# A change to a kernel

A Trainium2 kernel in raw Bass. Each change is traced through the code before it is run; then its result is given, and at the end why.

## The inputs

From the reference program:

~~~python
kernel_name = 'mk_flamingo_gated_d1_seqx_r8_1b50e6'
~~~

The reference program's inputs, by name, type and shape:

~~~text
x: float32 [32, 64, 256]
ctx_2048: float32 [32, 64, 256]
mask_BxSx4224_bf0: bool [32, 64, 528]
g_xattn: float32 [1]
g_ffn: float32 [1]
L0_xattn_wq: float32 [256, 256]
L0_xattn_wk: float32 [256, 256]
L0_xattn_wv: float32 [256, 256]
L0_xattn_wo: float32 [256, 256]
L0_ffn_gate_w: float32 [8, 256]
L0_ffn_expert_fc1: float32 [8, 176, 256]
L0_ffn_expert_fc2: float32 [8, 176, 256]
L0_ffn_expert_proj: float32 [8, 256, 176]
L0_ffn_shared_fc1: float32 [704, 256]
L0_ffn_shared_fc2: float32 [704, 256]
L0_ffn_shared_proj: float32 [256, 704]
L0_ffn_shared_gate_w: float32 [1, 256]
~~~

## The kernel

This version passes the check below. Parts that the changes do not touch are left out, as marked.

~~~python
from contextlib import ExitStack
import concourse.bass as bass
from concourse import mybir
P = 128
N_TOK, D = 2048, 256
KD = D // P
SEQ = 64
CH = 512
N_CH = N_TOK // CH
TPC = CH // P
N_T = N_TOK // P
N_E, TOP = 8, 2
F_E = 176
F_TAIL = F_E - P
DUP = 64
TAIL_K = DUP + F_TAIL
F_S = 704
S_FULL = F_S // P
S_REST = F_S - S_FULL * P
S_BLK = S_FULL + 1
PIECE_AT = ((0, 2), (0, 4), (1, 3), (1, 4), (1, 5), (2, 1), (2, 1), (2, 2), (2, 3), (2, 4))
TABLE_AT = ((1, 0), (1, 1), (1, 2))
PADS_AT = 4
EPS = 1e-5
# ... lines 25 to 30 stand in the diff
VOID = N_E * CAP
WA_W = 4 * KD * D
SFC_BLKS = 2 * S_FULL + 1
SFC_W = KD * SFC_BLKS * P
SW_W = SFC_W + S_BLK * D
SW_TAIL = KD * KD * CH
SW_HEAD = SW_W - SW_TAIL
SW_PIECE = SW_HEAD // (N_CH - 1)
SW_PIECES = N_CH + 1
EFC_W = N_E * KD * 2 * F_E
EPJ_W = N_E * 2 * D
E_PER_CH = 5
E_PIECES = 2 * E_PER_CH
E_PIECE = 973
EW_W = E_PIECES * E_PIECE
assert EW_W >= EFC_W + EPJ_W and SW_PIECE * (N_CH - 1) == SW_HEAD and SW_TAIL == 2048
C_ID = 0
C_HALF = C_ID + P
C_EPS = C_HALF + TPC
C_NEG = C_EPS + TPC
C_TOK = C_NEG + TPC
C_DUM = C_TOK + TOP * N_T
C_W = C_DUM + SLOT_TILES
R_IOTA = 0
R_THR = R_IOTA + N_E * TPC
R_SCAN = R_THR + N_E * N_T
R_ONES = R_SCAN + N_E * (TPC + 1)
R_BASE = R_ONES + N_E
R_TRI = R_BASE + N_E
R_TILE = R_TRI + 2 * P
R_ROW = R_TILE + SLOT_TILES * N_E
# ... lines 62 to 68 left out
I32 = mybir.dt.int32
ALU = mybir.AluOpType
ACT = mybir.ActivationFunctionType
AX_X = mybir.AxisListType.X
def ds(start, size):
    return slice(start, start + size) if isinstance(start, int) else bass.ds(start, size)
NEW, OLD = 0, 1
THREE = ((0, 0), (0, 1), (1, 0))
def ring(base, j, depth=2):
    return base + max(0, j - depth + 1)
def build(nc, x, ctx_t, wa, sw, ew, rw, gates, consts, rconsts, out):
    with ExitStack() as stack:
        def sb(name, shape, dt):
            return stack.enter_context(nc.sbuf_tensor(name, shape, dt))
        def sem(name):
            return stack.enter_context(nc.semaphore(name))
        xs_d = nc.dram_tensor("xs_d", [VOID + P, ROW], F32, kind="Internal").ap()
        y2_d = nc.dram_tensor("y2_d", [TOP * N_TOK + SLOTS, D], F32, kind="Internal").ap()
        y2_t = y2_d[0:TOP * N_TOK, :].rearrange("(i c p j) d -> i c p j d", i=TOP, c=N_CH, j=TPC)
        out_t = out.rearrange("(t p) d -> t p d", p=P)
        out_c = out.rearrange("(c j p) d -> c p j d", j=TPC, p=P)
        EW = [sb(f"ew_{s}", [P, EW_W], F32R) for s in ("hi", "lo")]
        SW = [sb(f"sw_{s}", [P, SW_W], F32R) for s in ("hi", "lo")]
        XT = [sb(f"xt_{s}", [P, N_CH, KD, CH], F32R) for s in ("hi", "lo")]
        SH = [sb(f"sh_{s}", [P, 2, CH], F32R) for s in ("hi", "lo")]
        RW = sb("router", [P, KD, RW_COLS], F32R)
        WA = [e[:, 0:2048].rearrange("p (w k n) -> p w k n", w=4, k=KD) for e in EW]
        WVO = [e[:, 2048:2560].rearrange("p (k n) -> p k n", k=KD) for e in EW]
        KC = [[e.rearrange("p (m j x n) -> p m j x n", m=KD, j=TPC, x=2) for e in half]
              for half in ([e[:, 2560:4608] for e in EW], [s[:, SW_HEAD:SW_W] for s in SW])]
        QT = [[e[:, 4608:5632].rearrange("p (m n) -> p m n", m=KD) for e in EW], SH]
# ... lines 100 to 105 stand in the diff
        SPJ = [s[:, SFC_W:SW_W].rearrange("p (b n) -> p b n", b=S_BLK) for s in SW]
        EXT = [t[:, 0, :, :].rearrange("p k (r n) -> p r k n", r=4) for t in XT]
        EHT = [t[:, 1, :, :].rearrange("p k (r n) -> p r k n", r=4) for t in XT]
        XN = sb("xn2_all", [P, N_T, ROW], F32)
        ST = sb("weight_stage", [P, 2, 1024], F32)
        STF_ALL = ST[:].rearrange("p r n -> p (r n)")
        STF = STF_ALL[:, 0:SW_PIECE]
        WK = sb("work", [P, 6400], F32)
        C = sb("consts_sb", [P, C_W], F32)
        RWF = sb("router_f", [P, KD, RW_COLS], F32)
        G = sb("gates_sb", [P, 2], F32)
        TG = sb("tanh_gates", [P, 2], F32)
        XA = WK[:, 0:1024].rearrange("p (j n) -> p j n", j=TPC)
        XB = WK[:, 1024:2048].rearrange("p (j n) -> p j n", j=TPC)
        CR = WK[:, 2048:3072].rearrange("p (k n) -> p k n", k=KD)
        LGT = WK[0:RW_ROWS, 4096:4608]
        PR = WK[:, 4608:5120].rearrange("p (r x s n) -> p r x s n", r=2, x=2, s=2)
        RT = WK[:, 3072:3072 + 9 * N_E * TPC].rearrange("p (i n) -> p i n", i=9)
        SX = WK[:, 3360:3360 + N_E * (TPC + 1)].rearrange("p (e j) -> p e j", e=N_E)
        CUM = WK[:, 3400:3400 + N_E * (TPC + 1)].rearrange("p (e j) -> p e j", e=N_E)
        RS = WK[:, 3440:3504].rearrange("p (i n) -> p i n", i=8)
        ROWS = WK[0:1, 3504:3696]
        KEEP = WK[:, 3704:3704 + N_E * (TPC + 1)]
        RC = WK[:, 5120:5120 + R_W]
        V8 = WK[:, 6072:6200].rearrange("p (t e) -> p t e", e=N_E)
        I8 = WK[:, 6200:6328].bitcast(U32).rearrange("p (t e) -> p t e", e=N_E)
        STH = WK[:, 0:1024].rearrange("p (r n) -> p r n", r=2)
        SHF = WK[:, 1024:2048].rearrange("p (r n) -> p r n", r=2)
        SX2 = WK[:, 2048:3072].rearrange("p (j n) -> p j n", j=TPC)
        EY = WK[:, 3072:4096].rearrange("p (r n) -> p r n", r=4)
        EX = WK[:, 4096:4096 + 4 * ROW].rearrange("p (r n) -> p r n", r=4)
        ETH = WK[:, 5184:5536].rearrange("p (r n) -> p r n", r=2)
        EH = WK[:, 5536:6048].rearrange("p (r n) -> p r n", r=2)
        Y2 = [EW[0][:, i * N_T * D:(i + 1) * N_T * D].bitcast(F32).rearrange("p (t n) -> p t n", n=D) for i in range(TOP)]
# ... lines 140 to 144 left out
        mv1 = sb("ln1_mean_var", [P, TPC, 2], F32)
        rs1 = sb("ln1_rstd", [P, TPC], F32)
        nb1 = sb("ln1_bias", [P, TPC], F32)
        st2 = sb("ln2_stats", [P, TPC, 6], F32)
        mv2 = sb("ln2_mean_var", [P, TPC, 2], F32)
        rs2 = sb("ln2_rstd", [P, TPC], F32)
        nb2 = sb("ln2_bias", [P, TPC], F32)
        nmx = sb("neg_max", [P, 2], F32)
        den = sb("softmax_sum", [P, TPC], F32)
        rden = sb("softmax_scale", [P, TPC], F32)
        LG = sb("logits", [P, N_T, N_E + 1], F32)
        PADROW = sb("pad_row", [P, ROW], F32)
        POS = sb("slot_of_pair", [P, TOP, N_T], U32)
        GS = sb("shared_gate", [P, N_T], F32)
        EIDF = sb("expert_of_tile_f", [1, SLOT_TILES + 1], F32)
        EID = sb("expert_of_tile", [1, SLOT_TILES + 1], I32)
        ROF = sb("row_of_tile_f", [1, SLOT_TILES + 1], F32)
        ROFI = sb("row_of_tile", [1, SLOT_TILES + 1], I32)
        ENDI = sb("end_of_expert", [1, N_E], I32)
        MASK = WK[0:1, 4096:4096 + SLOT_TILES * N_E].rearrange("p (i e) -> p i e", e=N_E)
        PROD = WK[0:1, 4608:4608 + SLOT_TILES * N_E].rearrange("p (i e) -> p i e", e=N_E)
        B = [stack.enter_context(nc.psum_tensor(f"bank{i}", [P, 512], F32)) for i in range(8)]
        ident = C[:, C_ID:C_ID + P]
        d_const, d_rw, d_ct, d_rc = map(sem, ("d_const", "d_rw", "d_ct", "d_rc"))
        d_sw, d_x2 = map(sem, ("d_sw", "d_x2"))
        d_wa, d_ew = ([sem(f"d_{n}{i}") for i in range(3)] for n in ("wa", "ew"))
        d_zero, d_z, d_out = map(sem, ("d_zero", "d_z", "d_out"))
        d_sc = [sem(f"d_scatter{c}") for c in range(N_CH)]
        d_x = [sem(f"d_xin{c}") for c in range(N_CH)]
        d_pad, d_x2_end, p_end, d_x0 = map(sem, ("d_pad", "d_x2_end", "p_end", "d_x0_second"))
        d_ex = [sem(f"d_ex{i}") for i in range(4)]
# ... lines 176 to 182 stand in the diff
        p_vo, a_wvo, v_wvo = map(sem, ("p_wvo", "a_wvo", "v_wvo"))
        p_xt, p_qk, p_v, p_sc, p_pt, p_av, p_x2t, p_rt, p_lg = map(
            sem, ("p_xt", "p_qk", "p_v", "p_sc", "p_pt", "p_av", "p_x2t", "p_rt", "p_lg"))
        a_xt, a_ct, a_qk, a_v, a_exp, a_pt, a_x2t, a_lg = map(
            sem, ("a_xt", "a_ct", "a_qk", "a_v", "a_exp", "a_pt", "a_x2t", "a_lg"))
        v_st1, v_mv1, v_xn, v_xt, v_qk, v_v, v_mx, v_pt = map(
            sem, ("v_st1", "v_mv1", "v_xn", "v_xt", "v_qk", "v_v", "v_mx", "v_pt"))
        v_rd, v_x2, v_st2, v_mv2, v_x2t, v_lg = map(
            sem, ("v_rd", "v_x2", "v_st2", "v_mv2", "v_x2t", "v_lg"))
        g_var1, g_rs1, g_var2, g_rs2, g_ct = map(sem, ("g_var1", "g_rs1", "g_var2", "g_rs2", "g_ct"))
        v_keep, a_xn, a_xn2, g_pw1, g_pw2 = map(sem, ("v_keep", "a_xn", "a_xn2", "g_pow1", "g_pow2"))
        v_r, v_sh, a_r, a_gs, v_oh, p_r, v_pos, v_eid = map(
            sem, ("v_route", "v_shift", "a_route", "a_gate", "v_onehot", "p_route", "v_pos", "v_eid"))
        p_fc, p_pj, a_th, a_hh, v_h, v_hl, v_z = map(
            sem, ("p_fc", "p_pj", "a_th", "a_hh", "v_h", "v_hl", "v_z"))
        e_xx, e_fc, e_hx, e_pj = map(sem, ("e_xx", "e_fc", "e_hx", "e_pj"))
        e_xh, e_th, e_hh, e_y = map(sem, ("e_xh", "e_th", "e_hh", "e_y"))
        e_xl, e_h, e_hl = map(sem, ("e_xl", "e_h", "e_hl"))
        v_c2, g_c2 = map(sem, ("v_c2", "g_c2"))
        block = stack.enter_context(nc.Block())
        LAST = N_CH - 1
        LAST_FIRST = (LAST,) + tuple(range(LAST))
        E_STEPS = SLOT_TILES + 2
        def e_steps(step):
            for s in range(E_STEPS):
                step(s, s % 4, s // 4)
        def live(s, back):
            return 0 <= s - back < SLOT_TILES
        def rows_bank(t):
            return B[2 + t] if t < 2 else B[t % 2]
        def first_bank(c, p):
# ... lines 214 to 224 left out
        def _(sp):
# ... lines 226 to 229 left out
            def load_ctx(c):
                sp.wait_ge(a_ct, c)
                sp.wait_ge(g_ct, c)
# ... lines 233 to 277 left out
            def store_sums(s):
                sp.wait_ge(v_z, 4 * s + 4 if s < PRE - 1 else 4 * s + 2)
                if s == PRE - 1:
                    sp.wait_ge(a_z, 2)
# ... lines 282 to 338 left out
        def _(pe):
            def chain(dst, pairs, waits=()):
                for n, (a, b) in enumerate(pairs):
                    for at, semaphore, count in waits:
# ... lines 343 to 346 left out
            def transposed(bank, tiles, done):
                for n, src in enumerate(tiles):
                    for k in range(KD):
                        o = k * 2 * P + n * P
                        last = nc.tensor.transpose(bank[:, o:o + P], src[:, k * P:(k + 1) * P], ident)
                last.then_inc(done, 1)
            def first_norm(c, p):
                if c > 1:
                    pe.wait_ge(v_pt, 4 * c - 5 + p)
                elif c == 1:
                    pe.wait_ge(v_qk, 3 + p)
                if c == 0:
                    pe.wait_ge(v_xn, 2 * p + 2)
                else:
                    pe.wait_ge(a_xn, 4 * c - 4 + 2 * p + 2)
                transposed(first_bank(c, p), [XA[:, 2 * p + n, :] for n in range(2)], p_xt)
            def project(c, i):
                w, m = i // 2, i % 2
                if c == 0:
                    bank, waits = B[(2, 3, 6, 7)[i]], []
                else:
                    bank, waits = B[3], [(0, v_qk, 4 * c + i)]
                order = [(k, a, b) for k in range(KD) for a, b in THREE]
                if c == 0:
                    order = [(k, a, b) for a, b in ((0, 0), (1, 0), (0, 1)) for k in range(KD)]
                if i == 0:
                    waits = waits + [(0, a_xt, 2 * c + 2), (4 if c == 0 else 1, v_xt, 2 * c + 2)]
                if c == 0 and m == 0:
                    waits = waits + [(0, wa_hi, w + 1), (2, wa_lo, w + 1)]
                last = chain(bank[:],
                             [(WA[a][:, w, k, m * P:(m + 1) * P], XNT[c % 2][b][:, k, :]) for k, a, b in order],
                             waits)
                last.then_inc(p_qk, 1)
            def scores(c, j):
# ... lines 381 to 392 stand in the diff
                for x, (src, w) in enumerate((([xnt[a][:, :, j * P:(j + 1) * P] for a in range(2)], WVO),
                                              ([keys[a][:, :, j, OLD, :] for a in range(2)], [w[:, 3] for w in WA]))):
                    last = chain(B[2][:, x * D:(x + 1) * D],
                                 [(src[a][:, k, :], w[b][:, k, :]) for k in range(KD) for a, b in THREE],
                                 [(0, v_v, 4 * c + j)] if x == 0 else ())
                last.then_inc(p_v, 1)
            def probs_t(c, j):
                pe.wait_ge(a_exp, 4 * c + j + 1)
                if j == 0:
                    if c == 0:
                        pe.wait_ge(v_xt, 2)
                    elif c < LAST:
                        pe.wait_ge(v_xt, 2 * c + 3)
                    else:
                        pe.wait_ge(v_pt, 4 * c - 1)
                elif j == 1:
                    if c > 0:
                        pe.wait_ge(v_x2t, 2 * c - 1)
                    else:
                        pe.wait_ge(v_wvo, 1)
                elif j == 2:
                    if c > 0:
                        pe.wait_ge(v_x2t, 2 * c)
                    else:
                        pe.wait_ge(v_pt, 1)
                else:
                    pe.wait_ge(v_pt, 4 * c + 2)
                for x in range(2):
                    last = nc.tensor.transpose(B[j % 2][:, x * P:(x + 1) * P],
                                               PR[:, j % 2, x, :, :].rearrange("p s n -> p (s n)"), ident)
                last.then_inc(p_pt, 1)
            def attend(c, j):
                waits = [(0, a_pt, 4 * c + j + 1), (0, v_x2, 4 * c + j - 1),
                         (1, v_v, 4 * c + j + 1), (2, v_pt, 4 * c + j + 1)]
                if j < 2 and c == 0:
                    waits = waits + [(0, v_xt, 3 + j)]
                if j >= 2 and c > 0:
                    waits = waits + [(0, a_lg, c) if j == 2 else (0, v_lg, c)]
                last = chain(B[6 + j % 2][:, 0:D],
                             [(PT[a][:, j % 2, x, :], VO[b][:, j, x, :]) for x in range(2) for a, b in THREE], waits)
                last.then_inc(p_av, 1)
            def second_norm(c, p):
                pe.wait_ge(a_xn2, 4 * c + 2 * p + 2)
                if c == LAST:
                    pe.wait_ge(a_exp, 4 * N_CH)
# ... lines 438 to 444 left out
            def router(c):
                waits = [(0, v_x2t, 2 * c + 2), (0, rw_lo, 1), (0, v_x2, 4 * min(c + 1, LAST) + (1 if c < LAST else 4))]
                last = chain(B[6][0:RW_COLS, :],
                             [(RW[:, k, :], XT[b][:, c, k, :]) for k in range(KD) for b in range(2)], waits)
# ... lines 449 to 458 left out
            def route(c):
                bank, o = (B[1], 0) if c == LAST else (B[7], D) if c == LAST - 1 else (B[4], 0)
# ... lines 461 to 468 left out
                else:
                    pe.wait_ge(a_exp, 4 * (c + 2) + 3)
                nc.tensor.matmul(bank[:, o:o + N_E * TPC], RC[:, R_TRI:R_TRI + P], SX[:, :, 1:TPC + 1], start=True, stop=False)
                last = nc.tensor.matmul(bank[:, o:o + N_E * TPC], RC[:, R_TRI + P:R_TRI + 2 * P], CUM[:, :, 0:TPC],
                                        start=False, stop=True)
                if c == LAST:
                    last = nc.tensor.matmul(bank[:, o + N_E * TPC:o + N_E * (TPC + 1)], RC[:, R_TRI + P:R_TRI + 2 * P],
# ... lines 476 to 480 left out
            def fc(s, j, halves=(0, 1)):
                for i in halves[:2 if full_at(s, j) else 1]:
                    last = chain(B[pair(s, j) + i][:],
                                 [(SFC[a][:, k, 2 * block_at(s, j) + i, :], XT[b][:, s, k, :]) for k in range(KD) for a, b in THREE],
# ... lines 485 to 495 left out
            for m in range(KD):
                last = chain(B[1][:, m * D:(m + 1) * D],
                             [(WA[a][:, 2, k, m * P:(m + 1) * P], WA[b][:, 3, k, :]) for k in range(KD) for a, b in THREE],
# ... lines 499 to 577 left out
            def pj(s, j):
                full, w_at = full_at(s, j), block_at(s, j)
                if full:
                    parts = [(SH[a][:, j % 2, :], SPJ[b][:, w_at, :]) for a, b in THREE]
                else:
                    parts = [(SH[0][:, j % 2, :], SPJ[b][:, w_at, :]) for b in range(2)]
                for t in range(TPC):
# ... lines 585 to 599 left out
                    if (s, j) == (PRE - 1, S_FULL) and t < TPC - 1:
                        last.then_inc(p_pre, 1)
# ... lines 602 to 650 left out
            def up(s, u, fcs=None):
                fcs = fcs or upper(s, u)
                last = chain(B[2 + u % 2][:, 0:2 * F_E],
                             [(EXT[a][:, u % 2, k, :], fcs[k][b]) for k in range(KD) for a, b in THREE],
                             [(0, e_xl, s + 1)])
                last.then_inc(e_fc, 1)
            def e_step(s, u, m):
# ... lines 658 to 674 left out
                if s in (2, 3):
                    pe.wait_ge(a_z, s - 1)
# ... lines 677 to 685 left out
                if pjs:
                    last = chain(B[6 + u % 2][:, 0:D],
                                 [(EHT[a][:, u % 2, 0, :], pjs[0][b]) for a, b in THREE]
# ... lines 689 to 706 left out
        def _(act):
# ... lines 708 to 724 left out
                at_least(act, p_v, 4 * c - 4)
                copy(KC[c % 2][0][:, :, :, OLD, :], CR[:].rearrange("p k (j n) -> p k j n", j=TPC)).then_inc(a_ct, 1)
            def first_hi(c, p):
                act.wait_ge(p_xt, 2 * c + p + 1)
                at_least(act, p_v, 4 * c - 4)
                copy(XNT[c % 2][0][:, :, p * 2 * P:(p + 1) * 2 * P], first_bank(c, p)[:].rearrange("p (k n) -> p k n", k=KD)).then_inc(a_xt, 1)
            def first_apply(c, tiles=range(TPC)):
                act.wait_ge(g_rs1, c + 2)
                act.wait_ge(p_xt, 2 * c)
                for j in tiles:
                    nc.scalar.activation(XA[:, j, :], XNR[:, c * TPC + j, :], ACT.Identity, bias=nb1[:, j:j + 1], scale=rs1[:, j:j + 1]).then_inc(a_xn, 1)
            def second_apply(c, p):
                act.wait_ge(g_rs2, 2 * c + p + 1)
                for j in (2 * p, 2 * p + 1):
                    nc.scalar.activation(XNR[:, c * TPC + j, :], XB[:, j, :], ACT.Identity, bias=nb2[:, j:j + 1],
                                         scale=rs2[:, j:j + 1]).then_inc(a_xn2, 1)
            def project_hi(c, i):
                bank = B[(2, 3, 6, 7)[i]] if c == 0 else B[3]
                act.wait_ge(p_qk, 4 * c + i + 1)
                at_least(act, p_sc, 4 * c - 4)
                if i < 2:
                    copy(QT[c % 2][0][:, i, :], bank[:], scale=D ** -0.5).then_inc(a_qk, 1)
                else:
                    copy(KC[c % 2][0][:, i - 2, :, NEW, :], bank[:].rearrange("p (j n) -> p j n", j=TPC)).then_inc(a_qk, 1)
            def v_hi(c, j):
                act.wait_ge(p_v, 4 * c + j + 1)
                act.wait_ge(p_av, 4 * c)
                copy(VO[0][:, j, :, :], B[2][:].rearrange("p (x n) -> p x n", x=2)).then_inc(a_v, 1)
            def exps(c, j):
                act.wait_ge(v_mx, 4 * c + j + 1)
# ... lines 755 to 765 stand in the diff
                copy(PT[0][:, j % 2, :, :], B[j % 2][:, 0:2 * P].rearrange("p (x n) -> p x n", x=2)).then_inc(a_pt, 1)
            def second_hi(c, p):
                act.wait_ge(p_x2t, 2 * c + p + 1)
                copy(XT[0][:, c, :, p * 2 * P:(p + 1) * 2 * P], (B[4 + p] if c == LAST else B[1 - p])[:].rearrange("p (k n) -> p k n", k=KD)).then_inc(a_x2t, 1)
            def logits(c):
                act.wait_ge(p_rt, c + 1)
                act.wait_ge(p_lg, c)
                copy(LGT, B[6][0:RW_ROWS, :]).then_inc(a_lg, 1)
            def shared_hi(c):
                act.wait_ge(d_sw, 16 * c + 16)
                copy(SW[0][:, c * SW_PIECE:(c + 1) * SW_PIECE], STF).then_inc(sw_hi, 1)
            def shared_tail_hi(i):
                act.wait_ge(d_sw, 16 * (LAST + 2))
                at = SW_HEAD + i * 1024
                copy(SW[0][:, at:at + 1024], ST[:, i, :]).then_inc(sw_hi, 1)
            def route_exp(c):
                act.wait_ge(v_sh, c + 1)
                nc.scalar.activation(RT[:, 1, :], RT[:, 0, :], ACT.Exp).then_inc(a_r, 1)
            weight_hi(0)
            first_hi(0, 0)
            first_hi(0, 1)
            weight_hi(1)
            weight_hi(2)
            weight_hi(3)
            project_hi(0, 0)
            cached_hi(0)
            for i in range(1, 4):
                project_hi(0, i)
            act.wait_ge(p_vo, 1)
            copy(WVO[0], B[1][:].rearrange("p (k n) -> p k n", k=KD)).then_inc(a_wvo, 1)
# ... lines 796 to 870 left out
            def s_silu(s, j):
                rows = P if full_at(s, j) else S_REST
                act.wait_ge(p_fc, 6 * s + j + 1)
                at_least(act, v_h, 6 * s + j - 1)
                nc.scalar.activation(STH[0:rows, j % 2, :], B[pair(s, j)][0:rows, :], ACT.Silu).then_inc(a_th, 1)
            def s_hi(s, j):
                rows = P if full_at(s, j) else S_REST
                act.wait_ge(v_h, 6 * s + j + 1)
                at_least(act, p_pj, 6 * s + j - 1)
                copy(SH[0][0:rows, j % 2, :], SHF[0:rows, j % 2, :]).then_inc(a_hh, 1)
            def expert_weights(n):
                act.wait_ge(d_ew[n % 2], 16 * (n // 2) + 16)
                copy(EW[0][:, n * E_PIECE:(n + 1) * E_PIECE], ST[:, n % 2, 0:E_PIECE]).then_inc(ew_hi, 1)
            def e_step(s, u, m):
# ... lines 885 to 903 left out
                if s == 0:
                    act.wait_ge(d_z, 16 * (PRE - 1))
                    for t in (2, 3):
                        T = (PRE - 1) * TPC + t
                        if t == 2:
                            act.wait_ge(p_pre, 3)
                        else:
                            act.wait_ge(p_pj, 6 * PRE)
                        copy(SX2[:, t, :], B[4 + t][:, 0:D], scale=GS[:, T:T + 1]).then_inc(a_z, 1)
# ... lines 913 to 954 left out
        def _(dve):
# ... lines 956 to 963 left out
                    dve.wait_ge(d_x[c], 16)
                    dve.wait_ge(g_rs1, c + 1)
                for j in tiles:
                    last = nc.vector.bn_stats(st1[:, j, :], XNR[:, c * TPC + j, :])
                last.then_inc(v_st1, 1)
                dve.wait_ge(v_st1, done)
                for j in tiles:
                    last = nc.vector.bn_aggr(mv1[:, j, :], st1[:, j, :])
                last.then_inc(v_mv1, 1)
                if c == 0:
                    dve.wait_ge(v_mv1, done)
                    nc.vector.tensor_scalar(rs1[:, tiles[0]:tiles[0] + 2], mv1[:, tiles[0]:tiles[0] + 2, 1], EPS, None, ALU.add)\
                        .then_inc(g_var1, 1)
            def ln1_apply(p):
                dve.wait_ge(g_rs1, p + 1)
                for j in (2 * p, 2 * p + 1):
                    nc.vector.tensor_scalar(XA[:, j, :], XNR[:, j, :], mv1[:, j, 0:1], rs1[:, j:j + 1],
                                            ALU.subtract, ALU.mult).then_inc(v_xn, 1)
            def first_lo(c, p):
                dve.wait_ge(a_xt, 2 * c + p + 1)
                at = slice(p * 2 * P, (p + 1) * 2 * P)
                sub(XNT[c % 2][1][:, :, at], first_bank(c, p)[:].rearrange("p (k n) -> p k n", k=KD), XNT[c % 2][0][:, :, at]).then_inc(v_xt, 1)
            def project_lo(c, i):
                bank = B[(2, 3, 6, 7)[i]] if c == 0 else B[3]
                q, keys = QT[c % 2], KC[c % 2]
                dve.wait_ge(a_qk, 4 * c + i + 1)
                if i < 2:
                    nc.vector.scalar_tensor_tensor(out=q[1][:, i, :], in0=bank[:], scalar=D ** -0.5, in1=q[0][:, i, :].bitcast(F32),
                                                   op0=ALU.mult, op1=ALU.subtract).then_inc(v_qk, 1)
                else:
                    sub(keys[1][:, i - 2, :, NEW, :], bank[:].rearrange("p (j n) -> p j n", j=TPC),
# ... lines 995 to 1005 stand in the diff
            def probs_lo(c, j):
                dve.wait_ge(a_pt, 4 * c + j + 1)
                sub(PT[1][:, j % 2, :, :], B[j % 2][:, 0:2 * P].rearrange("p (x n) -> p x n", x=2),
                    PT[0][:, j % 2, :, :]).then_inc(v_pt, 1)
            def residual(c, j):
                if j % 2 == 0:
                    dve.wait_ge(a_exp, 4 * c + j + 2)
                    nc.vector.reciprocal(rden[:, j:j + 2], den[:, j:j + 2]).then_inc(v_rd, 2)
                    dve.wait_ge(v_rd, 4 * c + j + 2)
                if j == 0:
                    at_least(dve, d_x2, 16 * c)
                    at_least(dve, a_xn2, 4 * c)
                dve.wait_ge(p_av, 4 * c + j + 1)
                nc.vector.scalar_tensor_tensor(out=XB[:, j, :], in0=B[6 + j % 2][:, 0:D],
                                               scalar=rden[:, j:j + 1], in1=XNR[:, c * TPC + j, :],
                                               op0=ALU.mult, op1=ALU.add).then_inc(v_x2, 1)
                dve.wait_ge(v_x2, 4 * c + j + 1)
                nc.vector.bn_stats(st2[:, j, :], XB[:, j, :]).then_inc(v_st2, 1)
            def aggregate(c, p):
                dve.wait_ge(v_st2, 4 * c + 2 * p + 2)
                at_least(dve, g_rs2, 2 * c + p - 1)
                for j in (2 * p, 2 * p + 1):
                    last = nc.vector.bn_aggr(mv2[:, j, :], st2[:, j, :])
                last.then_inc(v_mv2, 1)
            def second_lo(c, p):
                dve.wait_ge(a_x2t, 2 * c + p + 1)
                at = slice(p * 2 * P, (p + 1) * 2 * P)
                sub(XT[1][:, c, :, at], (B[4 + p] if c == LAST else B[1 - p])[:].rearrange("p (k n) -> p k n", k=KD), XT[0][:, c, :, at]).then_inc(v_x2t, 1)
            def logits(c):
                dve.wait_ge(p_lg, c + 1)
                both = B[7][:, 0:TPC * 2 * RW_LO].rearrange("p (j x n) -> p j n x", j=TPC, x=2)[:, :, 0:N_E + 1, :]
                nc.vector.reduce_sum(LG[:, c * TPC:(c + 1) * TPC, :], both, AX_X).then_inc(v_lg, 1)
# ... lines 1038 to 1051 left out
            def shifted(c):
                t = slice(c * TPC, (c + 1) * TPC)
                dve.wait_ge(v_lg, c + 1)
                step(nc.vector.reduce_max(RS[:, 0, 0:TPC], LG[:, t, 0:N_E], AX_X))
                nc.vector.tensor_tensor(te(0), LG[:, t, 0:N_E], over_e(RS[:, 0, 0:TPC]), ALU.subtract).then_inc(v_sh, 1)
            def two_best(c):
                dve.wait_ge(a_r, c + 1)
                step(nc.vector.reduce_sum(RS[:, 1, 0:TPC], te(1), AX_X))
# ... lines 1060 to 1080 left out
            def slots(c):
# ... lines 1082 to 1089 left out
                t = slice(c * TPC, (c + 1) * TPC)
                for i in range(TOP):
                    step(nc.vector.tensor_tensor(et(5 + i), et(3 + i), at, ALU.mult))
                    step(nc.vector.reduce_sum(inside[:, i, :], et(5 + i).rearrange("p e t -> p t e"), AX_X))
# ... lines 1094 to 1106 left out
            def table_head(n, cum, coef, end, count):
# ... lines 1108 to 1112 left out
                step(nc.vector.reduce_sum(n, big, AX_X))
                step(nc.vector.tensor_tensor_scan(out=cum, data0=RC[0:1, R_ONES:R_ONES + N_E], data1=n, initial=0.0,
                                                  op0=ALU.mult, op1=ALU.add))
                step(nc.vector.tensor_scalar(coef, n, -float(P), float(CAP), ALU.mult, ALU.add))
                step(nc.vector.memset(coef[:, N_E - 1:N_E], PAD))
            def table_expert(cum):
                step(nc.vector.tensor_tensor(MASK, cum.unsqueeze(1).broadcast_to([1, SLOT_TILES, N_E]),
                                             RC[0:1, R_TILE:R_TILE + SLOT_TILES * N_E].rearrange("p (i e) -> p i e", e=N_E),
                                             ALU.is_le))
                step(nc.vector.reduce_sum(EIDF[:, 0:SLOT_TILES], MASK, AX_X))
                step(nc.vector.tensor_scalar(EIDF[:, 0:SLOT_TILES], EIDF[:, 0:SLOT_TILES], float(N_E - 1), None, ALU.min))
                step(nc.vector.tensor_copy(EID[:, 0:SLOT_TILES], EIDF[:, 0:SLOT_TILES]))
            def table_row(coef):
                step(nc.vector.tensor_tensor(PROD, MASK, coef.unsqueeze(1).broadcast_to([1, SLOT_TILES, N_E]), ALU.mult))
                step(nc.vector.reduce_sum(ROF[:, 0:SLOT_TILES], PROD, AX_X))
                step(nc.vector.tensor_tensor(ROF[:, 0:SLOT_TILES], ROF[:, 0:SLOT_TILES], RC[0:1, R_ROW:R_ROW + SLOT_TILES], ALU.add))
                step(nc.vector.tensor_scalar(ROF[:, 0:SLOT_TILES], ROF[:, 0:SLOT_TILES], float(VOID), None, ALU.min))
                nc.vector.tensor_copy(ROFI[:, 0:SLOT_TILES], ROF[:, 0:SLOT_TILES]).then_inc(v_eid, 1)
            def shared_gate():
                dve.wait_ge(a_gs, 1)
                step(nc.vector.tensor_scalar(GS[:], GS[:], 1.0, 0.5, ALU.add, ALU.mult))
                step(nc.vector.tensor_scalar(GS[:], GS[:], TG[:, 1:2], None, ALU.mult))
            def weight_lo(w):
                dve.wait_ge(wa_hi, w + 1)
                src = ST[:, w // 2, (w % 2) * KD * D:(w % 2 + 1) * KD * D].rearrange("p (k n) -> p k n", k=KD)
                if w == 3:
                    nc.vector.scalar_tensor_tensor(out=WA[1][:, w, :, :], in0=src, scalar=TG[:, 0:1],
                                                   in1=WA[0][:, w, :, :].bitcast(F32),
                                                   op0=ALU.mult, op1=ALU.subtract).then_inc(wa_lo, 1)
                else:
                    sub(WA[1][:, w, :, :], src, WA[0][:, w, :, :]).then_inc(wa_lo, 1)
            nc.vector.memset(PADROW[:, 0:D], 0.0)
            nc.vector.memset(PADROW[:, D:D + 1], PAD)
# ... lines 1146 to 1152 stand in the diff
            dve.wait_ge(d_const, 16)
            nc.vector.tensor_copy(PAY[:, :, :, 0], C[:, C_TOK:C_TOK + TOP * N_T].rearrange("p (i t) -> p i t", i=TOP))
            ln1_apply(1)
            weight_lo(0)
            first_lo(0, 0)
            first_lo(0, 1)
            weight_lo(1)
            weight_lo(2)
            weight_lo(3)
            project_lo(0, 0)
            ln1_stats(1)
            project_lo(0, 1)
            project_lo(0, 2)
            project_lo(0, 3)
            dve.wait_ge(a_wvo, 1)
            sub(WVO[1], B[1][:].rearrange("p (k n) -> p k n", k=KD), WVO[0]).then_inc(v_wvo, 1)
            def router_low():
                dve.wait_ge(rw_hi, 1)
                low = slice(RW_LO, RW_ROWS)
                sub(RW[:, :, low], RWF[:, :, low], RW[:, :, 0:N_E + 1]).then_inc(rw_lo, 1)
            row_max(0, 0)
            row_max(0, 1)
            v_lo(0, 0)
            probs_lo(0, 0)
            first_lo(1, 0)
            first_lo(1, 1)
            row_max(0, 2)
            ln1_stats(2)
            v_lo(0, 1)
            probs_lo(0, 1)
            project_lo(1, 0)
# ... lines 1184 to 1255 left out
            def combine(n):
# ... lines 1257 to 1259 left out
                t = slice(c * TPC + n % 2 * 2, c * TPC + n % 2 * 2 + 2)
                nc.vector.tensor_tensor(XNR[:, t, :], Y2[0][:, t, :], Y2[1][:, t, :], ALU.add).then_inc(v_c2, 1)
            def s_mult(s, j):
                rows = P if full_at(s, j) else S_REST
                h2 = B[pair(s, j) + 1][0:rows, :] if full_at(s, j) else B[pair(s, j)][S_REST:2 * S_REST, :]
# ... lines 1265 to 1272 left out
                nc.vector.tensor_tensor(SHF[0:rows, j % 2, :], STH[0:rows, j % 2, :], h2, ALU.mult).then_inc(v_h, 1)
            def s_lo(s, j):
                rows = P if full_at(s, j) else S_REST
                dve.wait_ge(a_hh, 6 * s + j + 1)
                lo = SH[1][:, j % 2, :] if full_at(s, j) else SH[0][S_REST:2 * S_REST, j % 2, :]
                sub(lo, SHF[0:rows, j % 2, :], SH[0][0:rows, j % 2, :]).then_inc(v_hl, 1)
            def expert_weights(n):
                dve.wait_ge(ew_hi, n + 1)
                sub(EW[1][:, n * E_PIECE:(n + 1) * E_PIECE], ST[:, n % 2, 0:E_PIECE], EW[0][:, n * E_PIECE:(n + 1) * E_PIECE])\
# ... lines 1282 to 1299 left out
            def e_step(s, u, m):
# ... lines 1301 to 1318 left out
                if s == 0:
                    dve.wait_ge(p_pre, 2)
# ... lines 1321 to 1356 left out
            dve.wait_ge(p_pre, 1)
# ... lines 1358 to 1375 left out
        @block.gpsimd
        def _(pool):
            def rstd(mv, rs, nb, n0, n1, var_done, pow_done, rs_done, base):
                nc.gpsimd.tensor_tensor(nb[:, n0:n1], mv[:, n0:n1, 0], C[:, C_NEG:C_NEG + n1 - n0], ALU.mult)
                nc.gpsimd.tensor_tensor(rs[:, n0:n1], mv[:, n0:n1, 1], C[:, C_EPS:C_EPS + n1 - n0], ALU.add).then_inc(var_done, 1)
                pool.wait_ge(var_done, base)
                nc.gpsimd.tensor_tensor(rs[:, n0:n1], rs[:, n0:n1], C[:, C_HALF:C_HALF + n1 - n0], ALU.pow).then_inc(pow_done, 1)
                pool.wait_ge(pow_done, base if pow_done is g_pw2 else base - 2)
                nc.gpsimd.tensor_tensor(nb[:, n0:n1], nb[:, n0:n1], rs[:, n0:n1], ALU.mult).then_inc(rs_done, 1)
            def rstd1_first(p):
                pool.wait_ge(g_var1, p + 1)
                t = slice(2 * p, 2 * p + 2)
                nc.gpsimd.tensor_tensor(rs1[:, t], rs1[:, t], C[:, C_HALF:C_HALF + 2], ALU.pow).then_inc(g_rs1, 1)
            def rstd1(c):
                pool.wait_ge(v_mv1, c + 2)
                if c == 1:
                    pool.wait_ge(v_xn, 4)
                elif c > 1:
                    pool.wait_ge(a_xn, 4 * c - 4)
                rstd(mv1, rs1, nb1, 0, TPC, g_var1, g_pw1, g_rs1, c + 2)
            def rstd2(c, p):
                pool.wait_ge(v_mv2, 2 * c + p + 1)
                if c > 0:
                    pool.wait_ge(a_xn2, 4 * c - 2 + 2 * p)
                rstd(mv2, rs2, nb2, 2 * p, 2 * p + 2, g_var2, g_pw2, g_rs2, 2 * c + p + 1)
            def cached_lo(c):
                pool.wait_ge(a_ct, c + 1)
                keys = KC[c % 2]
                for k in range(KD):
                    for j in (0, 2):
                        last = nc.gpsimd.tensor_tensor(keys[1][:, k, j:j + 2, OLD, :],
                                                       CR[:, k, j * P:(j + 2) * P].rearrange("p (j n) -> p j n", j=2),
                                                       keys[0][:, k, j:j + 2, OLD, :].bitcast(F32), ALU.subtract)
                last.then_inc(g_ct, 1)
            pool.wait_ge(d_const, 16)
            def scatter(c, i):
                t = slice(c * TPC, (c + 1) * TPC)
                pool.wait_ge(v_pos, c + 1)
                at_least(pool, d_sc[c], 16 * TPC * i)
                nc.gpsimd.tensor_tensor(XN[:, t, D:D + 2], PAY[:, i, t, :], XN[:, t, D + 2:D + 4], ALU.add).then_inc(g_pay, 1)
                paid[0] += 1
                pool.wait_ge(g_pay, paid[0])
                for n in range(c * TPC, (c + 1) * TPC):
                    nc.gpsimd.indirect_dma_start(out=xs_d, out_offset=bass.IndirectOffsetOnAxis(ap=POS[:, i, n:n + 1], axis=0),
                                                 in_=XN[:, n, :], in_offset=None).then_inc(d_sc[c], 16)
            paid = [0]
            rstd1_first(0)
            rstd1_first(1)
            cached_lo(0)
            rstd1(1)
            for c in range(N_CH):
                if c > 0:
                    rstd2(c - 1, 1)
                if c < LAST:
                    cached_lo(c + 1)
                if c == LAST:
                    scatter(c - 3, 1)
                rstd2(c, 0)
                if c > 1:
                    scatter(c - 2, 0)
                if c + 2 < N_CH:
                    rstd1(c + 2)
                if c < LAST:
                    pool.wait_ge(sw_hi, c + 1)
                    for q in range(4):
                        at = slice(q * SW_PIECE // 4, (q + 1) * SW_PIECE // 4)
                        to = slice(c * SW_PIECE + at.start, c * SW_PIECE + at.stop)
                        last = nc.gpsimd.tensor_tensor(SW[1][:, to], STF[:, at], SW[0][:, to].bitcast(F32), ALU.subtract)
                    last.then_inc(sw_lo, 1)
            rstd2(LAST, 1)
            scatter(LAST - 2, 1)
            for c in (LAST - 1, LAST):
                for i in range(TOP):
                    scatter(c, i)
            pool.wait_ge(d_x2, 16 * N_CH)
            pool.wait_ge(d_x2_end, 16)
            pool.wait_ge(d_zero, 16 * (1 + TPC))
            pool.wait_ge(d_z, 16 * PRE)
            for n in range(SLOT_TILES):
                pool.wait_ge(e_ix, n + 1)
                pool.wait_ge(e_y, n + 1)
                nc.gpsimd.indirect_dma_start(out=y2_d, out_offset=bass.IndirectOffsetOnAxis(ap=IX[:, n:n + 1], axis=0),
                                             in_=EY[:, n % 4, :], in_offset=None,
                                             compute_op=ALU.add).then_inc(d_ey[n % 4], 16)
            def combine(n):
                c = LAST_FIRST[n // 2]
                pool.wait_ge(d_y[0][c], 16)
                pool.wait_ge(d_y[1][c], 16)
                t = slice(c * TPC + n % 2 * 2, c * TPC + n % 2 * 2 + 2)
# ... lines 1465 to 1473 stand in the diff
    f = np.float32
    def rows(w):
        return np.ascontiguousarray(w.T.reshape(KD, P, -1).transpose(1, 0, 2))
    x = a["x"].reshape(N_CH, TPC, P, D).transpose(0, 2, 1, 3)
    ctx = a["ctx_2048"].reshape(N_TOK, D)
    ctx_t = ctx.reshape(N_CH, CH, KD, P).transpose(0, 3, 2, 1)
    w = {n: a[f"L0_xattn_w{n}"] for n in "qkvo"}
    wa = np.stack([rows(w["q"]), rows(w["k"]), rows(w["v"].T), rows(w["o"])], 1).reshape(P, WA_W)
    fc1, fc2 = a["L0_ffn_shared_fc1"], a["L0_ffn_shared_fc2"]
    blocks = []
    for j in range(S_BLK):
        r = slice(j * P, min((j + 1) * P, F_S))
        blocks += [fc1[r], fc2[r]]
    sfc = rows(np.concatenate(blocks, 0)).reshape(P, KD, SFC_BLKS, P).transpose(0, 2, 1, 3)
    spj = np.zeros((S_BLK * P, D), f)
    spj[:F_S] = a["L0_ffn_shared_proj"].T
    spj[F_S:] = spj[F_S - S_REST:F_S]
    spj = spj.reshape(S_BLK, P, D).transpose(1, 0, 2)
    sw = np.concatenate([sfc.reshape(P, -1), spj.reshape(P, -1)], 1)
    efc = np.concatenate([a["L0_ffn_expert_fc1"], a["L0_ffn_expert_fc2"]], 1)
    efc = efc.transpose(2, 0, 1).reshape(KD, P, N_E, 2 * F_E).transpose(1, 2, 0, 3)
    proj = a["L0_ffn_expert_proj"].transpose(2, 0, 1)
    epj = np.zeros((P, N_E, 2, D), f)
    epj[:, :, 0] = proj[:P]
    epj[:F_TAIL, :, 1] = proj[P:]
    epj[DUP:TAIL_K, :, 1] = proj[P:]
    ew = np.zeros((P, EW_W), f)
    ew[:, :EFC_W] = efc.reshape(P, EFC_W)
    ew[:, EFC_W:EFC_W + EPJ_W] = epj.reshape(P, EPJ_W)
    rw = np.zeros((P, KD, RW_COLS), f)
    rw[:, :, :N_E + 1] = rw[:, :, RW_LO:RW_ROWS] = rows(np.concatenate([a["L0_ffn_gate_w"], a["L0_ffn_shared_gate_w"]], 0))
# ... lines 1505 to 1523 left out
def kernel(**inputs):
# ... lines 1525 to 1533 left out
    return r.results[0]["out_dram"].reshape(N_TOK // SEQ, SEQ, D)
~~~

## The check

Each version is built for the chip and then run in the instruction-level simulator with its race detector on. The run must end, and the outputs must be finite and agree with the reference within bounds. A version can fail by a data race, a semaphore race, a deadlock, NaN or inf, wrong values, a read of memory that it has not written, or a refusal by the build. The simulator fills memory that was never written with NaN and refuses most reads of bytes that still belong to an earlier tile.

## Change 1, to the kernel above

~~~diff
--- before.py
+++ after.py
@@ -25,6 +25,7 @@
 PRE = 3
 ROW = 272
 PAD = 1e6
+FAR = -1e28
 SLOT_TILES = (N_TOK * TOP + N_E * (P - 1)) // P
 SLOTS = SLOT_TILES * P
 CAP = N_TOK + P
@@ -100,6 +101,8 @@
         XNT = [[e[:, 5632:6656].rearrange("p (k n) -> p k n", k=KD) for e in EW], [t[:, N_CH - 1, :, :] for t in XT]]
         VO = [e[:, 6656:8704].rearrange("p (j x n) -> p j x n", j=TPC, x=2) for e in EW]
         PT = [e[:, 8704:9216].rearrange("p (r x n) -> p r x n", r=2, x=2) for e in EW]
+        SIDES = EW[0][:, 9216:9216 + P]
+        OTHERS = EW[0][:, 9216 + P:9216 + 3 * P]
         EFC = [e[:, 0:EFC_W] for e in EW]
         EPJ = [e[:, EFC_W:EFC_W + EPJ_W] for e in EW]
         SFC = [s[:, 0:SFC_W].rearrange("p (b k n) -> p k b n", k=KD, b=SFC_BLKS) for s in SW]
@@ -176,7 +179,7 @@
         d_ey = [sem(f"d_ey{i}") for i in range(4)]
         d_y = [[sem(f"d_y{i}_{c}") for c in range(N_CH)] for i in range(TOP)]
         g_pay, e_ix = map(sem, ("g_payload", "e_ix"))
-        p_pre, a_z = sem("p_pre"), sem("a_z")
+        p_pre, a_z, v_far, v_far0 = map(sem, ("p_pre", "a_z", "v_far", "v_far_zero"))
         zeroed, tanh_g, rw_hi, rw_lo = map(sem, ("zeroed", "tanh_g", "rw_hi", "rw_lo"))
         wa_hi, wa_lo, sw_hi, sw_lo, ew_hi, ew_lo = map(
             sem, ("wa_hi", "wa_lo", "sw_hi", "sw_lo", "ew_hi", "ew_lo"))
@@ -381,12 +384,12 @@
                 q, keys = QT[c % 2], KC[c % 2]
                 waits = [(0, a_exp, ring(4 * c, j))]
                 if j == 0:
-                    waits += [(0, v_qk, 4 * c + 4), (0, g_ct, c + 1)]
+                    waits += [(0, v_qk, 4 * c + 4), (0, g_ct, c + 1), (0, v_far, 1)]
                     if c > 2:
                         waits += [(0, v_pos, c - 2)]
                 last = chain(B[4 + j % 2][:, 0:2 * P],
                              [(q[a][:, m, j * P:(j + 1) * P], keys[b][:, m, j, :, :].rearrange("p x n -> p (x n)"))
-                              for m in range(KD) for a, b in THREE], waits)
+                              for m in range(KD) for a, b in THREE] + [(SIDES, OTHERS)], waits)
                 last.then_inc(p_sc, 1)
             def values(c, j):
                 xnt, keys = XNT[c % 2], KC[c % 2]
@@ -755,11 +758,8 @@
                 act.wait_ge(p_pt, ring(4 * c, j))
                 if j % 2 == 0:
                     at_least(act, v_rd, 4 * c - 2 + j)
-                for b in range(2):
-                    r = slice(b * SEQ, (b + 1) * SEQ)
-                    last = nc.scalar.activation(PR[r, j % 2, :, b, :], own_keys(B[4 + j % 2], b),
-                                                ACT.Exp, bias=nmx[r, j % 2:j % 2 + 1], accum_out=den[r, j:j + 1])
-                last.then_inc(a_exp, 1)
+                nc.scalar.activation(PR[:, j % 2, :, :, :].rearrange("p x s n -> p (x s n)"), B[4 + j % 2][:, 0:2 * P],
+                                     ACT.Exp, bias=nmx[:, j % 2:j % 2 + 1], accum_out=den[:, j:j + 1]).then_inc(a_exp, 1)
             def probs_hi(c, j):
                 act.wait_ge(p_pt, 4 * c + j + 1)
                 act.wait_ge(p_av, ring(4 * c, j))
@@ -995,11 +995,7 @@
                         keys[0][:, i - 2, :, NEW, :]).then_inc(v_qk, 1)
             def row_max(c, j):
                 dve.wait_ge(p_sc, 4 * c + j + 1)
-                for b in range(2):
-                    r = slice(b * SEQ, (b + 1) * SEQ)
-                    last = nc.vector.tensor_reduce(nmx[r, j % 2:j % 2 + 1], own_keys(B[4 + j % 2], b),
-                                                   mybir.AxisListType.XY, ALU.max, negate=True)
-                last.then_inc(v_mx, 1)
+                nc.vector.tensor_reduce(nmx[:, j % 2:j % 2 + 1], B[4 + j % 2][:, 0:2 * P], AX_X, ALU.max, negate=True).then_inc(v_mx, 1)
             def v_lo(c, j):
                 dve.wait_ge(a_v, 4 * c + j + 1)
                 sub(VO[1][:, j, :, :], B[2][:].rearrange("p (x n) -> p x n", x=2), VO[0][:, j, :, :]).then_inc(v_v, 1)
@@ -1146,7 +1142,13 @@
             nc.vector.memset(PADROW[:, D + 1:ROW], 0.0).then_inc(zeroed, 1)
             nc.vector.memset(XN[:, :, D:ROW], 0.0)
             nc.vector.memset(SX, 0.0)
-            nc.vector.memset(WK[:, 4608:5120], 0.0)
+            nc.vector.memset(EW[0][:, 9216:9216 + 3 * P].bitcast(F32), 0.0).then_inc(v_far0, 1)
+            dve.wait_ge(v_far0, 1)
+            for b in range(2):
+                r = slice(b * SEQ, (b + 1) * SEQ)
+                nc.vector.memset(SIDES[r, r].bitcast(F32), 1.0)
+                far = nc.vector.memset(OTHERS.rearrange("p (x s n) -> p x s n", x=2, s=2)[r, :, 1 - b, :].bitcast(F32), FAR)
+            far.then_inc(v_far, 1)
             ln1_stats(0, (0, 1))
             ln1_stats(0, (2, 3))
             ln1_apply(0)
@@ -1465,9 +1467,6 @@
                 nc.gpsimd.tensor_tensor(XNR[:, t, :], Y2[0][:, t, :], Y2[1][:, t, :], ALU.add).then_inc(g_c2, 1)
             for n in (1, 3, 5):
                 combine(n)
-def own_keys(bank, b):
-    rows = bank[b * SEQ:(b + 1) * SEQ, 0:2 * P]
-    return rows.rearrange("p (x s n) -> p x s n", x=2, s=2)[:, :, b, :]
 def layout(inputs):
     import numpy as np
     a = {k: np.asarray(v) for k, v in inputs.items()}
~~~

### Trace

1. Hunks in order.
- New constant `FAR = -1e28`.
- New views `SIDES` = `EW[0]` columns 9216..9343 and `OTHERS` = columns 9344..9599, both F32R.
- New semaphores `v_far`, `v_far0`.
- `scores`: wait `(0, v_far, 1)` at j == 0; a seventh pair `(SIDES, OTHERS)` in the chain into `B[4 + j % 2][:, 0:256]`.
- `exps`: one activation over 128 partitions and 256 columns, writing `PR[:, j % 2]` and `den[:, j]`; one `a_exp` increment.
- `row_max`: one reduce over the same region into `nmx[:, j % 2]`; one `v_mx` increment.
- VectorE prologue: the memset of `WK[:, 4608:5120]` goes; a zero memset of `EW[0]` 9216..9599, a wait on `v_far0`, four memsets, an increment of `v_far`.
- `own_keys` is removed.

2. Do the new views fit, and do they overlap an attention view? `EW_W` = 10 × 973 = 9730, and 9216 + 384 = 9600 lies below it. The attention views of `EW` run WA 0..2047, WVO ..2559, KC ..4607, QT ..5631, XNT ..6655, VO ..8703, `PT` 8704..9215. The masks start on the first column after `PT`. No new tensor is allocated.

3. Is the mask arithmetic right? The matmul gives out[m, n] = sum over k of SIDES[k, m] × OTHERS[k, n]. SIDES is 1 where k and m share a 64-block. For b = 0, partitions 0..63 of OTHERS hold FAR at s = 1; for b = 1, partitions 64..127 hold it at s = 0. Row m in half b therefore receives 64 × (−1e28) = −6.4e29 in columns with s ≠ b and exact zero where s = b. The `(x s n)` layout is the one `own_keys` used, whose `[:, :, b, :]` were the kept columns. −6.4e29 is finite in fp32. The row maximum comes from the 128 unmasked columns, so `nmx` keeps its value.

4. Does Exp of −6.4e29 give zero? The Trainium skill, "ScalarE activation tables: per-element evaluation and per-set limits", states that inputs beyond the high threshold use a saturation cubic; exp at the far negative end is zero. The masked entries of `PR` become 0 and add nothing to `den`.

5. The removed memset of `WK[:, 4608:5120]` carried no wait and no increment. Who writes `PR` before `probs_t` reads it? The new activation writes all 256 columns of slot j % 2 on all partitions, and `probs_t` opens with `pe.wait_ge(a_exp, 4 * c + j + 1)`. `PROD` shares `WK[0:1, 4608:...]` and is written whole by `table_row` before its reduce.

6. Counts. `a_exp` and `v_mx` still rise by one per (c, j): 1 at (0,0), 7 at (1,2), 16 at (3,3), matching `4 * N_CH`. `scores` waits `ring(4c, j)`: 0, 0, 1, 2 for c = 0, and 12, 12, 13, 14 for c = 3, so the bank's earlier exp has finished. Earlier, one increment on the last of two activations; now it sits on the only one. `exps` keeps its waits on `v_mx`, `p_pt` and `v_rd`, which cover the whole slot. ScalarE reads bank 4 or 5 only after `v_mx`, that is after VectorE's read ends.

7. Ordering of the memsets. The zero fill and the later fills write the same bytes; `dve.wait_ge(v_far0, 1)` separates them. The four fills are disjoint: SIDES [0:64, 0:64] and [64:128, 64:128], OTHERS on different partitions. `v_far` is attached to the last fill only. The Trainium skill, "PSUM — Partial Sum Buffer", calls the VectorE queue strict FIFO and says an engine-attached increment fires on completion; the last fill also starts in another quadrant than the b = 0 fills. TensorE's first read follows `(0, v_far, 1)` in `scores(0, 0)`, and the further wait `v_qk ≥ 4` comes from much later VectorE work. Each new semaphore has one increment and target 1. Can the wait cycle? The fills depend only on `v_far0` and precede `ln1_stats`, so `v_far` reaches 1 unconditionally.

8. Do the expert weights overwrite the masks too early? Piece n covers n × 973 onward; piece 9 covers 8757..9729, which holds the masks and also part of `PT` (8757..9215). `PT` is read by `attend(3, 3)`, which waits `a_pt ≥ 16`, behind `p_pt`, `a_exp ≥ 16`, `v_mx` and `p_sc ≥ 16`. Any ordering that protects `PT` from piece 9 thus also follows the last `scores` chain. `Y2[1]` ends at column 8191. The lines that place piece 9 are left out. `PIECE_AT` starts at (0, 2) of a phase whose shared-expert work needs `XT` from the second norm, after attention.

9. Operand legality in the chain. SIDES is [128, 128] stationary and OTHERS [128, 256] moving, both F32R like the six other pairs; the output is 256 fp32 columns in one bank. The start and stop flags are set in the left-out body of `chain`, which enumerates the pairs, so the seventh is simply the last one.

10. Who produces the F32R bytes? Every other F32R operand is written through an F32R destination: `copy(KC...)`, `sub(WA[1]...)`, and `tensor_tensor(SW[1][:, to], ...)`; `.bitcast(F32)` appears there on inputs only. The new memsets write through `.bitcast(F32)`, so an F32R matmul consumes bytes whose producer has an fp32 output. 0.0 and 1.0 are exact in any reduced format; −1e28 is not, though rounding it leaves the mask just as effective. The Trainium skill, "DMA: Bandwidth & Descriptors", notes that a float32r destination always casts, so the two types are distinct. Whether the build demands a rounding producer for an F32R operand, the Trainium skill does not say. This point stays open: the values are harmless, the legality is not settled by a printed line. Addresses are 4-byte aligned and the start partitions are 0 and 64.

11. New operand shapes. The activation reads PSUM [128, 256] with pointer bias [128, 1] and accumulator [128, 1]; the reduce over `AX_X` has a 2-D input and a [128, 1] output. Both agree in shape.

12. Weighing. Counts, bank handover, initialisation and mask values all close on printed lines. The riskiest new access is TensorE's read of SIDES and OTHERS: `(0, v_far, 1)` orders it after the fills, and the `PT` chain of step 8 orders it before piece 9. The one unsettled point is step 10, an fp32-typed memset of a value not exact in reduced precision feeding an F32R matmul, the only such producer in the printed code; a refusal there would be met first and on every schedule. It rests on builder behaviour that is not shown, so the printed lines favour a pass, by a narrow margin.

Verdict before the run: it passes the check (chance of passing: 52 in 100).

### Result

The version passed the check. It also gave the right result on a Trainium2 chip.

## Why change 1 passed

A near version failed with a data race:

~~~text
RaceCondition: Serialization hazard (Pool instruction with Q7 core 0 writing SBUF partitions 64-79 then Pool instruction with Q7 core 4 writing SBUF partitions 64-79): the earlier instruction is Pool instruction #9 and engine Pool is only synchronized with Pool instructions through #5 when the current instruction issues; two Q7 cores both reading, or both writing, the same 16 SBUF partitions at the same time can corrupt data and hang the Pool engine (seen on trn2 hardware). Make the Pool engine wait for the earlier instruction's completion before it issues the current one.
Earlier instruction:
[cut]
~~~

From that version to this one:

~~~diff
--- before.py
+++ after.py
@@ -180,5 +180,5 @@
         d_y = [[sem(f"d_y{i}_{c}") for c in range(N_CH)] for i in range(TOP)]
         g_pay, e_ix = map(sem, ("g_payload", "e_ix"))
-        p_pre, a_z, g_far, g_far0 = map(sem, ("p_pre", "a_z", "g_far", "g_far_zero"))
+        p_pre, a_z, v_far, v_far0 = map(sem, ("p_pre", "a_z", "v_far", "v_far_zero"))
         zeroed, tanh_g, rw_hi, rw_lo = map(sem, ("zeroed", "tanh_g", "rw_hi", "rw_lo"))
         wa_hi, wa_lo, sw_hi, sw_lo, ew_hi, ew_lo = map(
@@ -385,5 +385,5 @@
                 waits = [(0, a_exp, ring(4 * c, j))]
                 if j == 0:
-                    waits += [(0, v_qk, 4 * c + 4), (0, g_ct, c + 1), (0, g_far, 1)]
+                    waits += [(0, v_qk, 4 * c + 4), (0, g_ct, c + 1), (0, v_far, 1)]
                     if c > 2:
                         waits += [(0, v_pos, c - 2)]
@@ -1143,4 +1143,11 @@
             nc.vector.memset(XN[:, :, D:ROW], 0.0)
             nc.vector.memset(SX, 0.0)
+            nc.vector.memset(EW[0][:, 9216:9216 + 3 * P].bitcast(F32), 0.0).then_inc(v_far0, 1)
+            dve.wait_ge(v_far0, 1)
+            for b in range(2):
+                r = slice(b * SEQ, (b + 1) * SEQ)
+                nc.vector.memset(SIDES[r, r].bitcast(F32), 1.0)
+                far = nc.vector.memset(OTHERS.rearrange("p (x s n) -> p x s n", x=2, s=2)[r, :, 1 - b, :].bitcast(F32), FAR)
+            far.then_inc(v_far, 1)
             ln1_stats(0, (0, 1))
             ln1_stats(0, (2, 3))
@@ -1403,11 +1410,4 @@
                                                        keys[0][:, k, j:j + 2, OLD, :].bitcast(F32), ALU.subtract)
                 last.then_inc(g_ct, 1)
-            nc.gpsimd.memset(EW[0][:, 9216:9216 + 3 * P].bitcast(F32), 0.0).then_inc(g_far0, 1)
-            pool.wait_ge(g_far0, 1)
-            for b in range(2):
-                r = slice(b * SEQ, (b + 1) * SEQ)
-                nc.gpsimd.memset(SIDES[r, r].bitcast(F32), 1.0)
-                far = nc.gpsimd.memset(OTHERS.rearrange("p (x s n) -> p x s n", x=2, s=2)[r, :, 1 - b, :].bitcast(F32), FAR)
-            far.then_inc(g_far, 1)
             pool.wait_ge(d_const, 16)
             def scatter(c, i):
~~~

The weakest place was the construction of the mask: one zero fill over 128 partitions, then four fills on partitions 0..63 and 64..127, with no wait among the four.

The near version issued these as `nc.gpsimd.memset`. In a Pool compute instruction the Q7 cores are counted from the operand's start partition. A fill starting at 0 over 128 partitions gives partitions 64-79 to core 4; a fill starting at 64 gives them to core 0. The message reports core 0 and then core 4 writing 64-79, with Pool synchronized only through #5 while the earlier instruction is #9. The message is cut before it names them, but #5 to #9 matches the zero fill followed by the four fills, which makes #9 the b = 1 fill of `OTHERS`; the next Pool instruction in the code is the full-height write of `rs1` in `rstd1_first(0)`. `pool.wait_ge(g_far0, 1)` covered only the zero fill, and Pool never waited on `g_far`. The rule comes from the message: two cores on the same 16 partitions can corrupt data and hang Pool; it names partitions, not columns.

This version issues the fills as `nc.vector.memset`, so no Q7 core is involved. `dve.wait_ge(v_far0, 1)` orders the overwrite of the zeros, and `(0, v_far, 1)` in `scores` holds TensorE's first read. A masked score receives 64 × (−1e28) = −6.4e29 and drops out of `nmx` and `den`.

The trace in hindsight. Step 7 decided it: `v_far0` orders the fills, `v_far` orders TensorE's read, and no wait cycles; steps 3, 5 and 6 closed values, initialisation and counts. Step 4 asserted exp is zero at the far negative end from a page that names only a saturation cubic; the simulator pass and the chip run bear it out. Step 8 rested on left-out lines for the placement of piece 9 and guessed the phase of `PIECE_AT`; step 9 rested on the left-out body of `chain`. The doubt of step 10 is settled: the build accepted memsets through `.bitcast(F32)` feeding an F32R matmul, and that doubt lowered the confidence too far. The trace did not remark that keeping the fills off Pool mattered.

To carry over. When a change adds fills that start at a partition other than 0, note the engine: on GpSimd the Q7 cores count from the start partition, so Pool must wait for such a write to complete before another Pool instruction writes those partitions from a different start. On VectorE, check the wait between overlapping fills and the wait of the first reader.
